# A change to a kernel

A Trainium2 kernel in raw Bass. Each change is traced through the code before it is run; then its result is given, and at the end why.

## The inputs

The reference program's inputs, by name, type and shape:

~~~text
x: float32 [2, 1024, 256]
ctx_1024: float32 [2, 77, 256]
g_xattn: float32 [1]
g_ffn: float32 [1]
L0_xattn_Wq: float32 [256, 256]
L0_xattn_bq: float32 [256]
L0_xattn_Wk: float32 [256, 256]
L0_xattn_bk: float32 [256]
L0_xattn_Wv: float32 [256, 256]
L0_xattn_bv: float32 [256]
L0_xattn_Wo: float32 [256, 256]
L0_xattn_bo: float32 [256]
L0_ffn_router_w: float32 [8, 256]
L0_ffn_w1: float32 [8, 256, 1024]
L0_ffn_b1: float32 [8, 1024]
L0_ffn_w2: float32 [8, 1024, 256]
L0_ffn_b2: float32 [8, 256]
~~~

## The kernel

This version passes the check below.

~~~python
from contextlib import ExitStack
import numpy as np
import concourse.bass as bass
from concourse import mybir
ALU = mybir.AluOpType
ACT = mybir.ActivationFunctionType
F32 = mybir.dt.float32
BF16 = mybir.dt.bfloat16
FP16 = mybir.dt.float16
I32 = mybir.dt.int32
U32 = mybir.dt.uint32
AX_X = mybir.AxisListType.X
P = 128
B = 2
T = 1024
N = B * T
D = 256
DH = D // P
H = 16
HD = D // H
HH = H // DH
L = 77
E = 8
F = 1024
FT = F // P
CAP = -(-3 * N // (2 * E))
CT = CAP // P
NCH = N // P
CB = T // P
KT = -(-HH * L // P)
KW = KT * P
W = DH * KW
NT = DH * KT
EPS = 1e-5
PIECES = ((0, 4), (4, NT))
COARSE = 4
FINE = 2
GENERAL = 32
LIMIT = 1e-10
GUESS = (0.0497, -0.1, 0.22)
C_ID = 0
C_TRI = C_ID + P
C_ONE = C_TRI + P
C_HEAD = C_ONE + P
C_IND = C_HEAD + HH
C_IOTA = C_IND + NT * H
C_REV = C_IOTA + E
C_BASE = C_REV + E
C_ROW = C_BASE + E
C_ALL = C_ROW + 1
def constants():
    c = np.zeros((P, C_ALL), np.float32)
    neg = np.zeros((2 * H, W), np.float32)
    r = np.arange(P)
    c[:, C_ID:C_ID + P] = np.eye(P)
    c[:, C_TRI:C_TRI + P] = r[:, None] < r[None, :]
    c[:, C_ONE:C_ONE + P] = 1
    c[:, C_HEAD:C_HEAD + HH] = r[:, None] // HD == np.arange(HH)
    hk = np.arange(KW)
    head = np.where(hk < HH * L, hk // L, -1)
    sel = (np.arange(L)[:, None] == np.where(head >= 0, hk % L, -1)).astype(np.float32)
    for g in range(DH):
        hg = np.where(head >= 0, head + g * HH, -1)
        ind = hg.reshape(KT, P).T[:, :, None] == np.arange(H)
        c[:, C_IND + g * KT * H:C_IND + (g + 1) * KT * H] = ind.reshape(P, KT * H)
        neg[:, g * KW:(g + 1) * KW] = np.where(hg[None, :] == np.arange(2 * H)[:, None] % H, -1, 0)
    c[:, C_IOTA:C_IOTA + E] = np.arange(E)
    c[:, C_REV:C_REV + E] = E - np.arange(E)
    c[:, C_BASE:C_BASE + E] = np.arange(E) * CAP
    c[:, C_ROW] = E * CAP + r
    return {"cst": c, "sel": sel, "neg": neg}
class Link:
    def __init__(self, eng, sem):
        self.eng, self.sem, self.n, self.base = eng, sem, 0, 0
    def at(self, base):
        self.base, self.n = base, 0
    def __call__(self, ins):
        self.n += 1
        ins.then_inc(self.sem, 1)
        self.eng.wait_ge(self.sem, self.base + self.n)
def flamingo_layer(nc, x_d, ctx_d, gx_d, gf_d, wq_d, bq_d, wk_d, bk_d, wv_d, bv_d, wo_d, bo_d,
                   rw_d, w1_d, b1_d, w2_d, b2_d, cst_d, sel_d, neg_d, out_d):
    with ExitStack() as ctx:
        def sb(name, shape, dt=F32):
            return ctx.enter_context(nc.sbuf_tensor(name, shape, dt))
        def psum(name, shape, dt=F32):
            return ctx.enter_context(nc.psum_tensor(name, shape, dt))
        def sem(name):
            return ctx.enter_context(nc.semaphore(name))
        def sems(name, n=B):
            return [sem(f"{name}{i}") for i in range(n)]
        cst = sb("cst", [P, C_ALL])
        ident = cst[:, C_ID:C_ID + P]
        identb = sb("identb", [P, P], BF16)
        trib = sb("trib", [P, P], BF16)
        onesb = sb("onesb", [P, P], BF16)
        ones_row = cst[0:1, C_ONE:C_ONE + P]
        ind32 = cst[:, C_IND:C_IND + NT * H].rearrange("p (t h) -> p t h", t=NT)
        indb = sb("indb", [P, NT, H], BF16)
        indh = sb("indh", [P, NT, H], FP16)
        negb = sb("negb", [P, W], BF16)
        nega = sb("nega", [P, W], BF16)
        wq = sb("wq", [P, DH, D])
        wk = sb("wk", [P, DH, D])
        wv = sb("wv", [P, DH, D])
        wo = sb("wo", [P, DH, D])
        rows = sb("rows", [8, P])
        bcol = sb("bcol", [P, 4])
        bqs = sb("bqs", [P, DH])
        bvr = sb("bvr", [1, D])
        bob = sb("bob", [P, D])
        gcol = sb("gcol", [P, 2])
        tg = sb("tg", [P, 2])
        eps = sb("eps", [P, 1])
        rw = sb("rw", [E, D])
        rwT = sb("rwT", [P, DH, E])
        b1r = sb("b1r", [E * FT, P])
        b1T = sb("b1T", [P, E * FT])
        cx = sb("cx", [L, B, D])
        cxT = sb("cxT", [P, B, DH, L])
        sel = sb("sel", [L, KW])
        neg32 = sb("neg32", [2 * H, W])
        vs = sb("vs", [L, B, D])
        kT = sb("kT", [P, B, DH, L])
        ksum = sb("ksum", [P, B * DH])
        KB = sb("KB", [P, B, W])
        VB = sb("VB", [P, B, NT, P])
        x = sb("x", [P, NCH, D])
        x1 = sb("x1", [P, NCH, D])
        stats = sb("stats", [P, NCH, 6])
        mv = sb("mv", [P, NCH, 2])
        sd = sb("sd", [P, NCH])
        rs = sb("rs", [P, NCH])
        xn = sb("xn", [P, B, D])
        xnT = sb("xnT", [P, B, DH, P])
        qT = sb("qT", [P, DH, N])
        r16 = sb("r16", [P, B, W], BF16)
        msk = sb("msk", [P, B, W], BF16)
        rlo = sb("rlo", [P, B, W], FP16)
        r32 = sb("r32", [P, B, W])
        flag = sb("flag", [P, 2])
        flagi = sb("flagi", [1, 1], I32)
        off = sb("off", [P, B, H])
        cnt = sb("cnt", [P, B, H])
        step = sb("step", [P, B, H])
        rest = sb("rest", [P, B, H])
        parts = sb("parts", [P, B, 2 * H], BF16)
        partsT = sb("partsT", [P, B, P], BF16)
        oT = sb("oT", [P, B, DH, P])
        lg = sb("lg", [P, NCH, E])
        lmax = sb("lmax", [P, NCH])
        oh = sb("oh", [P, NCH, E])
        ohb = sb("ohb", [P, NCH, E], BF16)
        t3 = sb("t3", [P, NCH, E])
        t2 = sb("t2", [P, NCH])
        pos = sb("pos", [P, NCH])
        base = sb("base", [P, NCH])
        kept = sb("kept", [P, NCH])
        gate = sb("gate", [P, NCH])
        dstf = sb("dstf", [P, NCH])
        dsti = sb("dsti", [P, NCH], I32)
        srci = sb("srci", [P, NCH], I32)
        w1 = sb("w1", [P, 2, DH, F])
        w2 = sb("w2", [P, 2, FT, D])
        b2b = sb("b2b", [P, 2, D])
        bufr = sb("bufr", [P, 2, CT, D])
        bufT = sb("bufT", [P, 2, DH, CAP])
        hT = sb("hT", [P, FT, CAP])
        eo = sb("eo", [P, 2, CT, D])
        yg = qT[:].rearrange("p g n -> p (g n)").rearrange("p (c d) -> p c d", c=NCH)
        buf_d = nc.dram_tensor("dispatch_rows", [E * CAP + P, D], F32).ap()
        eo_d = nc.dram_tensor("expert_rows", [E * CAP, D], F32).ap()
        S = [psum(f"S{s}", [P, 3 * 512]) for s in range(B)]
        X = [psum(f"X{s}", [P, 512]) for s in range(B)]
        XT = [X[s][0:2 * H, 64:128].bitcast(BF16) for s in range(B)]
        s_cst = sem("s_cst")
        s_x = sems("s_x", 4)
        s_wk = sem("s_wk")
        s_w = sem("s_w")
        s_sel = sem("s_sel")
        s_neg = sem("s_neg")
        s_kb = sem("s_kb")
        s_small = sem("s_small")
        s_ctx = sem("s_ctx")
        s_zero = sem("s_zero")
        s_zsrc = sem("s_zsrc")
        s_vl = sem("s_vl")
        s_al = sem("s_al")
        s_vs = sem("s_vs")
        s_tg = sem("s_tg")
        s_xb = sem("s_xb")
        s_bob = sem("s_bob")
        s_smT = sem("s_smT")
        s_smc = sem("s_smc")
        s_cxT = sem("s_cxT")
        s_cxc = sem("s_cxc")
        s_kp = sem("s_kp")
        s_kc = sem("s_kc")
        s_vp = sem("s_vp")
        s_sp = sem("s_sp")
        s_vc = sem("s_vc")
        s_sd = sem("s_sd")
        s_var = sem("s_var")
        s_xn = sems("s_xn")
        s_xt = sems("s_xt")
        s_xc = sems("s_xc")
        s_qp = sems("s_qp")
        s_qc = sems("s_qc")
        s_n2 = sems("s_n2")
        s_n2p = sems("s_n2p")
        s_n2t = sems("s_n2t")
        s_n2c = sems("s_n2c")
        s_lgp = sems("s_lgp")
        s_lgc = sems("s_lgc")
        s_ohb = sem("s_ohb")
        s_pos = sem("s_pos")
        s_sh = sem("s_sh")
        s_ex = sem("s_ex")
        s_idx = sem("s_idx")
        s_disp = sem("s_disp")
        s_w1 = sems("s_w1")
        s_w2 = sems("s_w2")
        s_b2 = sems("s_b2")
        s_buf = sems("s_buf")
        s_bt = sem("s_bt")
        s_btc = sem("s_btc")
        s_h = sem("s_h")
        s_ge = sem("s_ge")
        s_eo = sem("s_eo")
        s_flp = sem("s_flp")
        s_fls = sem("s_fls")
        s_flag = sem("s_flag")
        s_eoc = sem("s_eoc")
        s_eod = sems("s_eod")
        s_yg = sems("s_yg", 4)
        s_fin = sem("s_fin")
        s_out = sem("s_out")
        class Attention:
            def __init__(self, name, steps):
                self.general, self.steps = name == "g", steps
                self.score = sems(name + "_score")
                self.relu = sems(name + "_relu")
                self.mask = sems(name + "_mask")
                self.sum = sems(name + "_sum")
                self.step = sems(name + "_step")
                self.stT = sems(name + "_stT")
                self.stc = sems(name + "_stc")
                self.fin = sems(name + "_fin")
                self.res = sems(name + "_res")
                self.o = sems(name + "_o")
                self.oc = sems(name + "_oc")
                self.y = sems(name + "_y")
                self.x1 = sems(name + "_x1")
                self.st = sem(name + "_st")
                self.link = sem(name + "_link")
                self.SC = 2 * (steps + 1)
                self.MK = 2 * (steps - (not self.general))
                self.SM = steps + 1
            def masked(self, k):
                return self.general or k > 0
            def fine(self, k):
                return self.general or k >= COARSE
            def rows(self, k):
                return 2 * H if self.fine(k) else H
            def masks(self, k):
                return 2 * k if self.general else 2 * (k - 1)
            def loop(self, eng, body):
                if self.general:
                    with eng.Fori(0, self.steps) as k:
                        body(k)
                else:
                    for k in range(self.steps):
                        body(k)
        first = Attention("a", COARSE + FINE)
        general = Attention("g", GENERAL)
        def unless_converged(eng):
            eng.wait_ge(s_flag, 1)
            return eng.If(eng.value_load(flagi[0:1, 0:1], min_val=0, max_val=1) > 0)
        block = ctx.enter_context(nc.Block())
        halves = lambda w: w.rearrange("(k p) n -> p k n", p=P)
        one = lambda ap, n: ap.rearrange("(a n) -> a n", a=1)
        @block.sync
        def _(sp):
            for s in range(2):
                sp.sem_inc(s_eod[s], 16)
            x_v = x_d.rearrange("(c p) d -> p c d", p=P)
            sp.dma_start(cst[:], cst_d).then_inc(s_cst, 16)
            sp.dma_start(wk[:], halves(wk_d)).then_inc(s_wk, 16)
            for k in range(4):
                sp.dma_start(x[:, 4 * k:4 * k + 4, :], x_v[:, 4 * k:4 * k + 4, :]).then_inc(s_x[k], 16)
            sp.dma_start(wq[:], halves(wq_d)).then_inc(s_w, 16)
            sp.dma_start(wo[:], halves(wo_d)).then_inc(s_w, 16)
            sp.wait_ge(s_zsrc, 1)
            half = CAP * E // 2
            for k in range(2):
                sp.dma_start(buf_d[k * half:(k + 1) * half, :].rearrange("(p r) d -> p (r d)", p=P),
                             x1[:, 0:half // P, :].rearrange("p c d -> p (c d)")).then_inc(s_zero, 16)
            def load_w1(e, s):
                sp.dma_start(w1[:, s], w1_d[bass.ds(e, 1)].rearrange("a (k p) f -> p (a k) f", p=P)).then_inc(s_w1[s], 16)
            def load_w2(e, s):
                sp.dma_start(w2[:, s], w2_d[bass.ds(e, 1)].rearrange("a (k p) d -> p (a k) d", p=P)).then_inc(s_w2[s], 16)
                sp.dma_start(b2b[:, s, :], b2_d[bass.ds(e, 1), :].to_broadcast([P, D])).then_inc(s_b2[s], 16)
            def load_rows(e, s):
                sp.dma_start(bufr[:, s], buf_d[bass.ds(e * CAP, CAP), :].rearrange("(c p) d -> p c d", p=P)).then_inc(s_buf[s], 16)
            for s in range(2):
                load_w1(s, s)
                load_w2(s, s)
            sp.wait_ge(s_disp, 16 * NCH)
            for s in range(2):
                load_rows(s, s)
            def store(e, s):
                sp.wait_ge(s_eoc, CT * (e + 2))
                sp.dma_start(eo_d[bass.ds(e * CAP, CAP), :].rearrange("(c p) d -> p c d", p=P), eo[:, s]).then_inc(s_eod[s], 16)
            with sp.Fori(0, E // 2 - 1) as i:
                for s in range(2):
                    e = 2 * i + s
                    sp.wait_ge(s_bt, e + 1)
                    load_rows(e + 2, s)
                    sp.wait_ge(s_h, FT * (e + 1))
                    load_w1(e + 2, s)
                    store(e, s)
                    load_w2(e + 2, s)
            for s in range(2):
                store(E - 2 + s, s)
            for k in range(4):
                sp.wait_ge(s_fin, 4 * (k + 1))
                sp.dma_start(out_d.rearrange("(c p) d -> p c d", p=P)[:, 4 * k:4 * k + 4, :],
                             x1[:, 4 * k:4 * k + 4, :]).then_inc(s_out, 16)
            sp.wait_ge(s_out, 64)
        @block.gpsimd
        def _(gp):
            nc.gpsimd.memset(KB[:], 0.0).then_inc(s_kb, 1)
            nc.gpsimd.memset(x1[:, 0:CAP * E // 2 // P, :], 0.0).then_inc(s_zsrc, 1)
            gp.wait_ge(s_bob, 1)
            with gp.Fori(0, CB) as i:
                for s in range(B):
                    c = i + CB * s
                    gp.wait_ge(s_xn[s], i + 1)
                    nc.gpsimd.tensor_tensor(x[:, bass.ds(c, 1), :], x[:, bass.ds(c, 1), :], bob[:].unsqueeze(1), ALU.add).then_inc(s_xb, 1)
            gp.wait_ge(s_zero, 32)
            for s in range(B):
                gp.wait_ge(s_n2p[s], CB + 1)
            gp.wait_ge(s_idx, 1)
            for c in range(NCH):
                gp.indirect_dma_start(out=buf_d, out_offset=bass.IndirectOffsetOnAxis(ap=dsti[:, c:c + 1], axis=0),
                                      in_=x[:, c, :], in_offset=None).then_inc(s_disp, 16)
            for s in range(2):
                gp.wait_ge(s_eod[s], 16 * (E // 2 + 1))
            for c in range(NCH):
                gp.indirect_dma_start(out=yg[:, c, :], out_offset=None, in_=eo_d,
                                      in_offset=bass.IndirectOffsetOnAxis(ap=srci[:, c:c + 1], axis=0)).then_inc(s_yg[c // 4], 16)
        @block.scalar
        def _(act):
            for s in range(B):
                act.sem_inc(s_qc[s], 1)
                act.sem_inc(s_n2p[s], 1)
                for q in (first, general):
                    act.sem_inc(q.relu[s], q.SC)
            act.sem_inc(s_ge, FT)
            act.dma_start(cx[:], ctx_d.rearrange("b l d -> l b d")).then_inc(s_ctx, 16)
            for dst, src in ((rows[0:2, :], bq_d.rearrange("(g p) -> g p", p=P)),
                             (rows[2:4, :], bk_d.rearrange("(g p) -> g p", p=P)),
                             (rw[:], rw_d),
                             (b1r[:], b1_d.rearrange("e (f p) -> (e f) p", p=P)),
                             (bvr[:], one(bv_d, D)),
                             (gcol[:, 0:1], one(gx_d, 1).to_broadcast([P, 1])),
                             (gcol[:, 1:2], one(gf_d, 1).to_broadcast([P, 1])),
                             (bob[:], one(bo_d, D).to_broadcast([P, D]))):
                act.dma_start(dst, src).then_inc(s_small, 16)
            act.dma_start(wv[:], halves(wv_d)).then_inc(s_w, 16)
            act.dma_start(sel[:], sel_d).then_inc(s_sel, 16)
            act.dma_start(neg32[:], neg_d).then_inc(s_neg, 16)
            act.wait_ge(s_cxT, 1)
            nc.scalar.copy(cxT[:].rearrange("p b k l -> p (b k l)"), X[1][:, 0:B * DH * L]).then_inc(s_cxc, 1)
            act.wait_ge(s_small, 16 * 8)
            nc.scalar.activation(tg[:], gcol[:], ACT.Tanh).then_inc(s_tg, 1)
            act.wait_ge(s_vp, 1)
            nc.scalar.copy(vs[:].rearrange("l b d -> l (b d)"), S[1][0:L, 0:B * D]).then_inc(s_vs, 1)
            act.wait_ge(s_var, 1)
            nc.scalar.activation(sd[:], mv[:, :, 1], ACT.Sqrt, bias=eps[:, 0:1]).then_inc(s_sd, 1)
            def turned_input(i, s):
                act.wait_ge(s_xt[s], i + 2)
                nc.scalar.copy(xnT[:, s].rearrange("p k t -> p (k t)"), X[s][:, 0:D]).then_inc(s_xc[s], 1)
            def queries(i, s):
                act.wait_ge(s_qp[s], i + 1)
                nc.scalar.activation(qT[:, 0, bass.ds(i * P + T * s, P)], S[s][:, 0:P], ACT.Identity,
                                     bias=bqs[:, 0:1], scale=HD ** -0.5)
                nc.scalar.activation(qT[:, 1, bass.ds(i * P + T * s, P)], S[s][:, P:2 * P], ACT.Identity,
                                     bias=bqs[:, 1:2], scale=HD ** -0.5).then_inc(s_qc[s], 1)
            for s in range(B):
                turned_input(0, s)
            with act.Fori(0, CB - 1) as i:
                for s in range(B):
                    queries(i, s)
                    turned_input(i + 1, s)
            for s in range(B):
                queries(CB - 1, s)
            def attend(q):
                def relu(i, s, k, out):
                    for n, (a, b) in enumerate(PIECES):
                        act.wait_ge(q.score[s], q.SC * i + 2 * k + n + 1)
                        nc.scalar.activation(out[:, s, a * P:b * P], S[s][:, a * P:b * P], ACT.Relu).then_inc(q.relu[s], 1)
                with act.Fori(0, CB) as i:
                    def step(k):
                        for s in range(B):
                            relu(i, s, k, r16)
                    q.loop(act, step)
                    for s in range(B):
                        relu(i, s, q.steps, r32)
                    for s in range(B):
                        act.wait_ge(q.o[s], i + 1)
                        nc.scalar.copy(oT[:, s].rearrange("p g t -> p (g t)"), S[s][:, 512:512 + D]).then_inc(q.oc[s], 1)
            attend(first)
            with unless_converged(act):
                attend(general)
            act.wait_ge(s_var, 2)
            nc.scalar.activation(sd[:], mv[:, :, 1], ACT.Sqrt, bias=eps[:, 0:1]).then_inc(s_sd, 1)
            with act.Fori(0, CB) as i:
                for s in range(B):
                    act.wait_ge(s_n2t[s], i + 2)
                    nc.scalar.copy(xnT[:, s].rearrange("p k t -> p (k t)"), X[s][:, 0:D]).then_inc(s_n2c[s], 1)
                    act.wait_ge(s_n2[s], i + 1)
                    nc.scalar.copy(x[:, bass.ds(i + CB * s, 1), :], xn[:, s:s + 1, :]).then_inc(s_n2p[s], 1)
            act.wait_ge(s_sh, 1)
            nc.scalar.activation(t3[:].rearrange("p c e -> p (c e)"), t3[:].rearrange("p c e -> p (c e)"), ACT.Exp).then_inc(s_ex, 1)
            with act.Fori(0, E) as e:
                for f in range(FT):
                    act.wait_ge(s_h, FT * e + f + 1)
                    nc.scalar.activation(hT[:, f, :], S[0][:, (f % 2) * 512:(f % 2) * 512 + CAP], ACT.Gelu,
                                         bias=b1T[:, bass.ds(FT * e + f, 1)]).then_inc(s_ge, 1)
        @block.vector
        def _(dve):
            for s in range(B):
                dve.sem_inc(s_lgc[s], 1)
                for q in (first, general):
                    dve.sem_inc(q.x1[s], 1)
                    dve.sem_inc(q.res[s], 1)
            dve.sem_inc(s_btc, DH)
            dve.sem_inc(s_eoc, CT)
            link = Link(dve, s_vl)
            nc.vector.memset(eps[:], EPS)
            nc.vector.memset(off[:], 0.0)
            nc.vector.memset(nega[:], 0.0)
            nc.vector.memset(negb[:], 0.0)
            link(nc.vector.memset(partsT[:], 0.0))
            dve.wait_ge(s_cst, 16)
            nc.vector.tensor_copy(identb[:], ident)
            nc.vector.tensor_copy(trib[:], cst[:, C_TRI:C_TRI + P])
            nc.vector.tensor_copy(onesb[:], cst[:, C_ONE:C_ONE + P])
            nc.vector.tensor_copy(indb[:], ind32)
            link(nc.vector.tensor_copy(indh[:], ind32))
            def norm_scales():
                for c in range(NCH):
                    ins = nc.vector.bn_aggr(mv[:, c, :], stats[:, c, :])
                ins.then_inc(s_var, 1)
            for k in range(4):
                dve.wait_ge(s_x[k], 16)
                for c in range(4 * k, 4 * k + 4):
                    ins = nc.vector.bn_stats(stats[:, c, :], x[:, c, :])
            link(ins)
            norm_scales()
            dve.wait_ge(s_smT, 1)
            nc.vector.tensor_copy(bcol[:], X[0][:, 0:4])
            nc.vector.tensor_copy(rwT[:].rearrange("p k e -> p (k e)"), X[0][:, 8:8 + DH * E])
            link(nc.vector.tensor_copy(b1T[:], X[0][:, 64:64 + E * FT]))
            nc.vector.tensor_scalar(bqs[:], bcol[:, 0:DH], HD ** -0.5, None, ALU.mult).then_inc(s_smc, 1)
            dve.wait_ge(s_kp, 1)
            for n in range(B * DH):
                b, g = divmod(n, DH)
                ins = nc.vector.tensor_scalar(kT[:, b, g, :], S[0][:, n * P:n * P + L], bcol[:, DH + g:DH + g + 1], None,
                                              ALU.add, ALU.add, accum_out=ksum[:, n:n + 1])
            link(ins)
            link(nc.vector.tensor_scalar(ksum[:], ksum[:], 1.0 / L, None, ALU.mult))
            for n in range(B * DH):
                b, g = divmod(n, DH)
                ins = nc.vector.tensor_scalar(kT[:, b, g, :], kT[:, b, g, :], ksum[:, n:n + 1], None, ALU.subtract)
            ins.then_inc(s_kc, 1)
            dve.wait_ge(s_kc, 1)
            dve.wait_ge(s_kb, 1)
            for n in range(B * DH):
                b, g = divmod(n, DH)
                nc.vector.tensor_tensor(KB[:, b, g * KW:g * KW + HH * L].rearrange("p (h l) -> p h l", h=HH),
                                        kT[:, b, g, :].unsqueeze(1).to_broadcast([P, HH, L]),
                                        cst[:, C_HEAD:C_HEAD + HH].unsqueeze(2).to_broadcast([P, HH, L]), ALU.mult)
            for g in range(DH):
                dve.wait_ge(s_sp, g + 1)
                for b in range(B):
                    ins = nc.vector.tensor_tensor(
                        VB[:, b, g * KT:(g + 1) * KT, :].rearrange("p t (h d) -> p t h d", d=HD),
                        S[g][:, 0:KT * D].rearrange("p (t b h d) -> p t b h d", b=B, d=HD, h=HH)[:, :, b],
                        ind32[:, g * KT:(g + 1) * KT, g * HH:(g + 1) * HH].unsqueeze(3).to_broadcast([P, KT, HH, HD]), ALU.mult)
            ins.then_inc(s_vc, 1)
            dve.wait_ge(s_tg, 1)
            nc.vector.tensor_scalar(bob[:], bob[:], tg[:, 0:1], None, ALU.mult).then_inc(s_bob, 1)
            dve.wait_ge(s_neg, 16)
            nc.vector.tensor_copy(negb[0:2 * H, :], neg32[:])
            link(nc.vector.tensor_copy(nega[0:H, :], neg32[0:H, :]))
            dve.wait_ge(s_sd, 1)
            link(nc.vector.reciprocal(rs[:], sd[:]))
            with dve.Fori(0, CB) as i:
                for s in range(B):
                    c = i + CB * s
                    dve.wait_ge(s_xt[s], i + 1)
                    nc.vector.tensor_scalar(xn[:, s:s + 1, :], x[:, bass.ds(c, 1), :], mv[:, bass.ds(c, 1), 0:1].squeeze(2),
                                            rs[:, bass.ds(c, 1)], ALU.subtract, ALU.mult).then_inc(s_xn[s], 1)
            def attend(q):
                link = Link(dve, q.link)
                fine_links, coarse_links, guess_links, end_links = 3, 2, 1, 2
                per_chunk = B * (end_links + (q.steps * fine_links if q.general else
                                              guess_links + (COARSE - 1) * coarse_links + FINE * fine_links))
                def mask(i, s, k, n):
                    if not q.masked(k):
                        return
                    cols = slice(PIECES[n][0] * P, PIECES[n][1] * P)
                    dve.wait_ge(q.relu[s], q.SC * (i + 1) + 2 * k + n + 1)
                    ins = nc.vector.tensor_scalar(msk[:, s, cols], r16[:, s, cols], 0.0, None, ALU.is_gt)
                    if q.fine(k):
                        ins = nc.vector.scalar_tensor_tensor(rlo[:, s, cols], S[s][:, cols], 0.0, r16[:, s, cols],
                                                             ALU.max, ALU.subtract)
                    ins.then_inc(q.mask[s], 1)
                def newton(i, s, k, before):
                    link.at(per_chunk * i + before)
                    dve.wait_ge(q.sum[s], q.SM * i + k + 1)
                    total, count = X[s][:, 0:H], X[s][:, H:2 * H]
                    if not q.masked(k):
                        link(nc.vector.tensor_scalar(step[:, s, :], total, GUESS[0], GUESS[1], ALU.mult, ALU.add))
                        nc.vector.tensor_scalar(parts[:, s, 0:H], step[:, s, :], GUESS[2], None, ALU.min).then_inc(q.step[s], 1)
                    else:
                        link(nc.vector.tensor_scalar(cnt[:, s, :], count, 1.0, None, ALU.max))
                        link(nc.vector.reciprocal(cnt[:, s, :], cnt[:, s, :]))
                        if not q.fine(k):
                            nc.vector.scalar_tensor_tensor(parts[:, s, 0:H], total, -1.0, cnt[:, s, :],
                                                           ALU.add, ALU.mult).then_inc(q.step[s], 1)
                        else:
                            nc.vector.scalar_tensor_tensor(parts[:, s, 0:H], total, -1.0, cnt[:, s, :], ALU.add, ALU.mult)
                            link(nc.vector.scalar_tensor_tensor(step[:, s, :], total, -1.0, cnt[:, s, :], ALU.add, ALU.mult))
                            nc.vector.tensor_tensor(parts[:, s, H:2 * H], step[:, s, :], parts[:, s, 0:H],
                                                    ALU.subtract).then_inc(q.step[s], 1)
                    return link.n
                def turned(i, s, k):
                    dve.wait_ge(q.stT[s], q.steps * i + k + 1)
                    nc.vector.tensor_copy(partsT[0:q.rows(k), s, :], XT[s][0:q.rows(k), :]).then_inc(q.stc[s], 1)
                with dve.Fori(0, CB) as i:
                    if q.general:
                        with dve.Fori(0, q.steps) as k:
                            for s in range(B):
                                mask(i, s, k, 0)
                                mask(i, s, k, 1)
                                assert newton(i, s, k, B * fine_links * k + fine_links * s) == fine_links
                                turned(i, s, k)
                        before = B * fine_links * q.steps
                    else:
                        before = 0
                        for k in range(q.steps):
                            for s in range(B):
                                mask(i, s, k, 1)
                                before += newton(i, s, k, before)
                                if (s, k) != (B - 1, q.steps - 1):
                                    mask(i, 1 - s, k + s, 0)
                                turned(i, s, k)
                    link.at(per_chunk * i + before)
                    for s in range(B):
                        dve.wait_ge(q.relu[s], q.SC * (i + 2))
                        nc.vector.tensor_copy(r16[:, s, :], r32[:, s, :]).then_inc(q.fin[s], 1)
                    for s in range(B):
                        dve.wait_ge(q.fin[s], 2 * i + 1)
                        nc.vector.tensor_tensor(rlo[:, s, :], r32[:, s, :], r16[:, s, :], ALU.subtract).then_inc(q.fin[s], 1)
                    for s in range(B):
                        c = i + CB * s
                        dve.wait_ge(q.y[s], i + 1)
                        if not q.general:
                            dve.wait_ge(s_xb, B * i + s + 1)
                        nc.vector.scalar_tensor_tensor(x1[:, bass.ds(c, 1), :], S[s][:, 1024:1024 + D].unsqueeze(1), tg[:, 0:1],
                                                       x[:, bass.ds(c, 1), :], ALU.mult, ALU.add).then_inc(q.x1[s], 1)
                    for s in range(B):
                        dve.wait_ge(q.sum[s], q.SM * (i + 1))
                        nc.vector.tensor_scalar(step[:, s, :], X[s][:, 0:H], -1.0, None, ALU.add).then_inc(q.res[s], 1)
                    for s in range(B):
                        c = i + CB * s
                        dve.wait_ge(q.x1[s], i + 2)
                        nc.vector.bn_stats(stats[:, bass.ds(c, 1), :].squeeze(1), x1[:, bass.ds(c, 1), :].squeeze(1)).then_inc(q.st, 1)
                    for s in range(B):
                        dve.wait_ge(q.res[s], i + 2)
                        link(nc.vector.tensor_tensor(rest[:, s, :], step[:, s, :], step[:, s, :], ALU.mult))
                        link(nc.vector.tensor_tensor(off[:, s, :], off[:, s, :], rest[:, s, :], ALU.max))
                    assert q.general or link.n + before == per_chunk
                dve.wait_ge(q.st, NCH)
            dve.wait_ge(s_zero, 32)
            attend(first)
            link(nc.vector.tensor_reduce(out=flag[:, 0:1], in_=off[:].rearrange("p b h -> p (b h)"), axis=AX_X, op=ALU.max))
            nc.vector.tensor_scalar(flag[:, 1:2], flag[:, 0:1], LIMIT, None, ALU.is_gt).then_inc(s_flp, 1)
            dve.wait_ge(s_fls, 1)
            nc.vector.tensor_scalar(flagi[:], X[0][0:1, 0:1], 1.0, None, ALU.min).then_inc(s_flag, 1)
            with unless_converged(dve):
                attend(general)
            norm_scales()
            dve.wait_ge(s_sd, 2)
            link(nc.vector.reciprocal(rs[:], sd[:]))
            def norm(i, s):
                c = i + CB * s
                dve.wait_ge(s_n2t[s], i + 1)
                dve.wait_ge(s_n2p[s], i + 1)
                nc.vector.tensor_scalar(xn[:, s:s + 1, :], x1[:, bass.ds(c, 1), :], mv[:, bass.ds(c, 1), 0:1].squeeze(2),
                                        rs[:, bass.ds(c, 1)], ALU.subtract, ALU.mult).then_inc(s_n2[s], 1)
            def logits(i, s):
                dve.wait_ge(s_lgp[s], i + 1)
                nc.vector.tensor_copy(lg[:, bass.ds(i + CB * s, 1), :], S[s][:, 0:E].unsqueeze(1)).then_inc(s_lgc[s], 1)
            for s in range(B):
                norm(0, s)
            with dve.Fori(0, CB - 1) as i:
                for s in range(B):
                    norm(i + 1, s)
                    logits(i, s)
            for s in range(B):
                logits(CB - 1, s)
            for s in range(B):
                dve.wait_ge(s_lgc[s], CB + 1)
            wide = lambda ap: ap.unsqueeze(2).to_broadcast([P, NCH, E])
            each = lambda c: cst[:, c:c + E].unsqueeze(1).to_broadcast([P, NCH, E])
            link(nc.vector.tensor_reduce(out=lmax[:], in_=lg[:], axis=AX_X, op=ALU.max))
            nc.vector.tensor_tensor(t3[:], lg[:], wide(lmax[:]), ALU.subtract).then_inc(s_sh, 1)
            link(nc.vector.tensor_tensor(oh[:], lg[:], wide(lmax[:]), ALU.is_equal))
            link(nc.vector.tensor_tensor(oh[:], oh[:], each(C_REV), ALU.mult))
            link(nc.vector.tensor_reduce(out=t2[:], in_=oh[:], axis=AX_X, op=ALU.max))
            link(nc.vector.tensor_tensor(oh[:], wide(t2[:]), each(C_REV), ALU.is_equal))
            nc.vector.tensor_copy(ohb[:], oh[:]).then_inc(s_ohb, 1)
            dve.wait_ge(s_ex, 1)
            link(nc.vector.tensor_reduce(out=t2[:], in_=t3[:], axis=AX_X, op=ALU.add))
            link(nc.vector.reciprocal(gate[:], t2[:]))
            link(nc.vector.tensor_scalar(gate[:], gate[:], tg[:, 1:2], None, ALU.mult))
            link(nc.vector.tensor_tensor(t3[:], oh[:], each(C_BASE), ALU.mult))
            link(nc.vector.tensor_reduce(out=base[:], in_=t3[:], axis=AX_X, op=ALU.add))
            dve.wait_ge(s_pos, 1)
            link(nc.vector.tensor_tensor(t3[:], X[0][:, 0:NCH * E].rearrange("p (c e) -> p c e", e=E), oh[:], ALU.mult))
            link(nc.vector.tensor_reduce(out=pos[:], in_=t3[:], axis=AX_X, op=ALU.add))
            link(nc.vector.tensor_scalar(kept[:], pos[:], float(CAP), None, ALU.is_lt))
            link(nc.vector.tensor_tensor(gate[:], gate[:], kept[:], ALU.mult))
            link(nc.vector.tensor_tensor(dstf[:], base[:], pos[:], ALU.add))
            link(nc.vector.tensor_scalar(dstf[:], dstf[:], cst[:, C_ROW:C_ROW + 1], None, ALU.subtract))
            link(nc.vector.tensor_tensor(dstf[:], dstf[:], kept[:], ALU.mult))
            link(nc.vector.tensor_scalar(dsti[:], dstf[:], cst[:, C_ROW:C_ROW + 1], None, ALU.add))
            link(nc.vector.tensor_scalar(pos[:], pos[:], float(CAP - 1), None, ALU.min))
            nc.vector.tensor_tensor(srci[:], base[:], pos[:], ALU.add).then_inc(s_idx, 1)
            with dve.Fori(0, E // 2) as i:
                for s in range(2):
                    e = 2 * i + s
                    dve.wait_ge(s_bt, e + 1)
                    for k in range(DH):
                        nc.vector.tensor_copy(bufT[:, s, k, :], X[k][:, 0:CAP]).then_inc(s_btc, 1)
                    dve.wait_ge(s_b2[s], 16 * i + 16)
                    dve.wait_ge(s_eod[s], 16 * (i + 1))
                    for t in range(CT):
                        dve.wait_ge(s_eo, CT * e + t + 1)
                        nc.vector.tensor_tensor(eo[:, s, t, :], S[1][:, 512 * t:512 * t + D], b2b[:, s, :], ALU.add).then_inc(s_eoc, 1)
            for k in range(4):
                dve.wait_ge(s_yg[k], 64)
                for c in range(4 * k, 4 * k + 4):
                    nc.vector.scalar_tensor_tensor(x1[:, c, :], yg[:, c, :], gate[:, c:c + 1], x1[:, c, :],
                                                   ALU.mult, ALU.add).then_inc(s_fin, 1)
        @block.tensor
        def _(pe):
            mm = nc.tensor.matmul
            def acc(out, lhsT, rhs, first):
                return mm(out, lhsT, rhs, start=first, stop=True, skip_group_check=True)
            for s in range(B):
                pe.sem_inc(s_xt[s], 1)
                pe.sem_inc(s_n2t[s], 1)
            pe.wait_ge(s_cst, 16)
            pe.wait_ge(s_ctx, 16)
            for b in range(B):
                for k in range(DH):
                    n = b * DH + k
                    last = nc.tensor.transpose(X[1][:, n * L:(n + 1) * L], cx[:, b, k * P:(k + 1) * P], ident[0:L, 0:L])
            last.then_inc(s_cxT, 1)
            pe.wait_ge(s_small, 16 * 8)
            nc.tensor.transpose(X[0][:, 0:4], rows[0:4, :], ident[0:4, 0:4])
            for k in range(DH):
                nc.tensor.transpose(X[0][:, 8 + k * E:8 + (k + 1) * E], rw[:, k * P:(k + 1) * P], ident[0:E, 0:E])
            nc.tensor.transpose(X[0][:, 64:64 + E * FT], b1r[:], ident[0:E * FT, 0:E * FT]).then_inc(s_smT, 1)
            pe.wait_ge(s_cxc, 1)
            pe.wait_ge(s_wk, 16)
            for n in range(B * DH):
                b, g = divmod(n, DH)
                for k in range(DH):
                    last = mm(S[0][:, n * P:n * P + L], wk[:, k, g * P:(g + 1) * P], cxT[:, b, k, :], start=k == 0, stop=k == DH - 1)
            last.then_inc(s_kp, 1)
            pe.wait_ge(s_w, 48)
            for b in range(B):
                out = S[1][0:L, b * D:(b + 1) * D]
                for k in range(DH):
                    mm(out, cxT[:, b, k, :], wv[:, k, :], start=k == 0, stop=False)
                last = mm(out, ones_row[:, 0:L], bvr[:], start=False, stop=True)
            last.then_inc(s_vp, 1)
            pe.wait_ge(s_kc, 1)
            pe.wait_ge(s_vs, 1)
            pe.wait_ge(s_sel, 16)
            for g in range(DH):
                for t in range(KT):
                    last = mm(S[g][:, t * D:(t + 1) * D].rearrange("p (b c) -> p b c", b=B), sel[:, t * P:(t + 1) * P],
                              vs[:, :, g * P:(g + 1) * P], start=True, stop=True)
                last.then_inc(s_sp, 1)
            pe.wait_ge(s_smc, 1)
            pe.wait_ge(s_vc, 1)
            def turn_input(i, s):
                pe.wait_ge(s_xn[s], i + 1)
                for k in range(DH):
                    last = nc.tensor.transpose(X[s][:, k * P:(k + 1) * P], xn[:, s, k * P:(k + 1) * P], ident)
                last.then_inc(s_xt[s], 1)
            def queries(i, s):
                pe.wait_ge(s_xc[s], i + 1)
                pe.wait_ge(s_qc[s], i + 1)
                for g in range(DH):
                    for k in range(DH):
                        last = mm(S[s][:, g * P:(g + 1) * P], wq[:, k, g * P:(g + 1) * P], xnT[:, s, k, :],
                                  start=k == 0, stop=k == DH - 1)
                last.then_inc(s_qp[s], 1)
            for s in range(B):
                turn_input(0, s)
            with pe.Fori(0, CB - 1) as i:
                for s in range(B):
                    queries(i, s)
                    turn_input(i + 1, s)
            for s in range(B):
                queries(CB - 1, s)
            for s in range(B):
                pe.wait_ge(s_qc[s], CB + 1)
            def attend(q):
                def scores(i, s):
                    pe.wait_ge(q.relu[s], q.SC * (i + 1))
                    pe.wait_ge(q.x1[s], i + 1)
                    for a, b in PIECES:
                        for t in range(a, b):
                            last = acc(S[s][:, t * P:(t + 1) * P], KB[:, s, t * P:(t + 1) * P],
                                       qT[:, t // KT, bass.ds(i * P + T * s, P)], t % 4 == 0)
                        last.then_inc(q.score[s], 1)
                def add(out, s, part, ind, n, first=False):
                    for t in range(*PIECES[n]):
                        last = acc(out, part[:, s, t * P:(t + 1) * P], ind[:, t, :], first and t == 0)
                    return last
                def sums(i, s, k):
                    if q.general or k == 0:
                        pe.wait_ge(q.res[s], i + 1)
                    for n in range(2):
                        pe.wait_ge(q.relu[s], q.SC * (i + 1) + 2 * k + n + 1)
                        last = add(X[s][:, 0:H], s, r16, indb, n, n == 0)
                        if q.masked(k):
                            pe.wait_ge(q.mask[s], q.MK * i + q.masks(k) + n + 1)
                            last = add(X[s][:, H:2 * H], s, msk, indb, n)
                        if q.fine(k):
                            last = add(X[s][:, 0:H], s, rlo, indh, n)
                    last.then_inc(q.sum[s], 1)
                def result_sums(i, s):
                    pe.wait_ge(q.fin[s], 2 * i + 2)
                    for n in range(2):
                        add(X[s][:, 0:H], s, r16, indb, n, n == 0)
                        last = add(X[s][:, 0:H], s, rlo, indh, n)
                    last.then_inc(q.sum[s], 1)
                def turn(i, s, k):
                    pe.wait_ge(q.step[s], q.steps * i + k + 1)
                    nc.tensor.transpose(XT[s][0:q.rows(k), :], parts[:, s, 0:q.rows(k)], identb[:]).then_inc(q.stT[s], 1)
                def move(i, s, k):
                    neg = negb if q.fine(k) else nega
                    pe.wait_ge(q.stc[s], q.steps * i + k + 1)
                    for a, b in PIECES:
                        for t in range(a, b):
                            last = acc(S[s][:, t * P:(t + 1) * P], neg[:, t * P:(t + 1) * P], partsT[:, s, :], False)
                        last.then_inc(q.score[s], 1)
                def keep_warm(s, n):
                    for _ in range(n):
                        mm(X[s][:, 128:512], identb[:], negb[:, 0:512 - 128], start=True, stop=True)
                with pe.Fori(0, CB) as i:
                    for s in range(B):
                        scores(i, s)
                    def step(k):
                        sums(i, 0, k)
                        keep_warm(1, 0)
                        turn(i, 0, k)
                        sums(i, 1, k)
                        move(i, 0, k)
                        keep_warm(0, 0)
                        turn(i, 1, k)
                        move(i, 1, k)
                    q.loop(pe, step)
                    for s in range(B):
                        pe.wait_ge(q.relu[s], q.SC * (i + 2))
                        for t in range(NT):
                            g = t // KT
                            last = acc(S[s][:, 512 + g * P:512 + (g + 1) * P], VB[:, s, t, :], r32[:, s, t * P:(t + 1) * P], t == 0)
                        last.then_inc(q.o[s], 1)
                    for s in range(B):
                        result_sums(i, s)
                    for s in range(B):
                        pe.wait_ge(q.oc[s], i + 1)
                        for g in range(DH):
                            last = mm(S[s][:, 1024:1024 + D], oT[:, s, g, :], wo[:, g, :], start=g == 0, stop=g == DH - 1)
                        last.then_inc(q.y[s], 1)
                for s in range(B):
                    pe.wait_ge(q.x1[s], CB + 1)
                    pe.wait_ge(q.res[s], CB + 1)
            attend(first)
            pe.wait_ge(s_flp, 1)
            mm(X[0][:, 0:1], cst[:, C_ONE:C_ONE + P], flag[:, 1:2], start=True, stop=True).then_inc(s_fls, 1)
            with unless_converged(pe):
                attend(general)
            def turn_normed(i, s):
                pe.wait_ge(s_n2[s], i + 1)
                for k in range(DH):
                    last = nc.tensor.transpose(X[s][:, k * P:(k + 1) * P], xn[:, s, k * P:(k + 1) * P], ident)
                last.then_inc(s_n2t[s], 1)
            def logits(i, s):
                pe.wait_ge(s_n2c[s], i + 1)
                pe.wait_ge(s_lgc[s], i + 1)
                for k in range(DH):
                    last = mm(S[s][:, 0:E], xnT[:, s, k, :], rwT[:, k, :], start=k == 0, stop=k == DH - 1)
                last.then_inc(s_lgp[s], 1)
            for s in range(B):
                turn_normed(0, s)
            with pe.Fori(0, CB - 1) as i:
                for s in range(B):
                    logits(i, s)
                    turn_normed(i + 1, s)
            for s in range(B):
                logits(CB - 1, s)
            pe.wait_ge(s_ohb, 1)
            for s in range(B):
                pe.wait_ge(s_lgc[s], CB + 1)
            acc(X[0][:, 0:NCH * E], trib[:], ohb[:].rearrange("p c e -> p (c e)"), True)
            for c in range(1, NCH):
                last = acc(X[0][:, c * E:NCH * E].rearrange("p (c e) -> p c e", e=E), onesb[:],
                           ohb[:, c - 1:c, :].to_broadcast([P, NCH - c, E]), False)
            last.then_inc(s_pos, 1)
            pe.wait_ge(s_idx, 1)
            def turn_rows(i, s):
                pe.wait_ge(s_buf[s], 16 * i + 16)
                pe.wait_ge(s_btc, DH * (2 * i + s + 1))
                for k in range(DH):
                    for t in range(CT):
                        last = nc.tensor.transpose(X[k][:, t * P:(t + 1) * P], bufr[:, s, t, k * P:(k + 1) * P], ident)
                last.then_inc(s_bt, 1)
            def up(i, s, f):
                e = 2 * i + s
                if f == 0:
                    pe.wait_ge(s_w1[s], 16 * i + 16)
                    pe.wait_ge(s_btc, DH * (e + 2))
                if f >= 2:
                    pe.wait_ge(s_ge, FT * (e + 1) + f - 1)
                else:
                    pe.wait_ge(s_ge, FT * (e + 1))
                for k in range(DH):
                    last = mm(S[0][:, (f % 2) * 512:(f % 2) * 512 + CAP], w1[:, s, k, f * P:(f + 1) * P], bufT[:, s, k, :],
                              start=k == 0, stop=k == DH - 1)
                last.then_inc(s_h, 1)
            def down(i, s, f):
                e = 2 * i + s
                if f == 0:
                    pe.wait_ge(s_w2[s], 16 * i + 16)
                    pe.wait_ge(s_eoc, CT * (e + 1))
                pe.wait_ge(s_ge, FT * (e + 1) + f + 1)
                for t in range(CT):
                    last = mm(S[1][:, 512 * t:512 * t + D], hT[:, f, t * P:(t + 1) * P], w2[:, s, f, :],
                              start=f == 0, stop=f == FT - 1)
                    if f == FT - 1:
                        last.then_inc(s_eo, 1)
            def expert(i, s, more):
                up(i, s, 0)
                for f in range(1, FT):
                    up(i, s, f)
                    down(i, s, f - 1)
                if more:
                    turn_rows(i + s, 1 - s)
                down(i, s, FT - 1)
            turn_rows(0, 0)
            with pe.Fori(0, E // 2 - 1) as i:
                for s in range(2):
                    expert(i, s, True)
            expert(E // 2 - 1, 0, True)
            expert(E // 2 - 1, 1, False)
_INPUTS = {
    "x": "x", "ctx_1024": "ctx", "g_xattn": "gx", "g_ffn": "gf",
    "L0_xattn_Wq": "wq", "L0_xattn_bq": "bq", "L0_xattn_Wk": "wk", "L0_xattn_bk": "bk",
    "L0_xattn_Wv": "wv", "L0_xattn_bv": "bv", "L0_xattn_Wo": "wo", "L0_xattn_bo": "bo",
    "L0_ffn_router_w": "rw", "L0_ffn_w1": "w1", "L0_ffn_b1": "b1", "L0_ffn_w2": "w2", "L0_ffn_b2": "b2",
}
def kernel(**inputs):
    import concourse.bacc as bacc
    from concourse.bass_utils import run_bass_kernel_spmd
    nc = bacc.Bacc("TRN2", target_bir_lowering=False, num_devices=1)
    arrays, args = {}, []
    for name, short in _INPUTS.items():
        a = np.ascontiguousarray(inputs[name])
        if name == "x":
            a = a.reshape(N, D)
        arrays[f"{short}_dram"] = a
    for name, a in constants().items():
        arrays[f"{name}_dram"] = a
    for name, a in arrays.items():
        args.append(nc.dram_tensor(name, a.shape, mybir.dt.from_np(a.dtype), kind="ExternalInput").ap())
    args.append(nc.dram_tensor("out_dram", (N, D), F32, kind="ExternalOutput").ap())
    flamingo_layer(nc, *args)
    r = run_bass_kernel_spmd(nc, [arrays], core_ids=[0])
    return r.results[0]["out_dram"].reshape(B, T, D)
~~~

## The check

Each version is built for the chip and then run in the instruction-level simulator with its race detector on. The run must end, and the outputs must be finite and agree with the reference within bounds. A version can fail by a data race, a semaphore race, a deadlock, NaN or inf, wrong values, a read of memory that it has not written, or a refusal by the build. The simulator fills memory that was never written with NaN and refuses most reads of bytes that still belong to an earlier tile. The race detector takes semaphore waits and drains, with what follows from them, as order. Queue order serves between TensorE's matmuls and transposes, except in the row-tile case below; on another engine it does not order a compute instruction's write after an earlier compute instruction's read, whatever the distance. It also counts as data races, when nothing orders them, two engines on one PSUM bank and 32-partition quadrant, reads included; two matmuls from different row tiles of one tiling mode into one bank and quadrant; and two Pool instructions in which different Q7 cores both read or both write the same 16 partitions, the cores being counted from each operand's start partition. A wait on an engine's compute instruction covers its earlier compute instructions. Most reads of SBUF or PSUM bytes last written under another tensor's name are refused, padding included.

## Change 1, to the kernel above

~~~diff
--- before.py
+++ after.py
@@ -728,6 +728,7 @@
                 def scores(i, s):
                     pe.wait_ge(q.relu[s], q.SC * (i + 1))
                     pe.wait_ge(q.x1[s], i + 1)
+                    pe.wait_ge(q.res[s], i + 1)
                     for a, b in PIECES:
                         for t in range(a, b):
                             last = acc(S[s][:, t * P:(t + 1) * P], KB[:, s, t * P:(t + 1) * P],
@@ -738,8 +739,6 @@
                         last = acc(out, part[:, s, t * P:(t + 1) * P], ind[:, t, :], first and t == 0)
                     return last
                 def sums(i, s, k):
-                    if q.general or k == 0:
-                        pe.wait_ge(q.res[s], i + 1)
                     for n in range(2):
                         pe.wait_ge(q.relu[s], q.SC * (i + 1) + 2 * k + n + 1)
                         last = add(X[s][:, 0:H], s, r16, indb, n, n == 0)
@@ -773,11 +772,11 @@
                         scores(i, s)
                     def step(k):
                         sums(i, 0, k)
-                        keep_warm(1, 0)
+                        keep_warm(1, 2)
                         turn(i, 0, k)
                         sums(i, 1, k)
                         move(i, 0, k)
-                        keep_warm(0, 0)
+                        keep_warm(0, 1)
                         turn(i, 1, k)
                         move(i, 1, k)
                     q.loop(pe, step)
~~~

### Trace

1. The diff, hunk by hunk.
- Hunk 1: `scores` gains `pe.wait_ge(q.res[s], i + 1)`. It touches `q.res[s]` and the writes to `S[s]`.
- Hunk 2: `sums` loses the same wait. It touches `X[s][:, 0:2H]`.
- Hunk 3: `keep_warm(1, 2)` after `sums(i, 0, k)` and `keep_warm(0, 1)` after `move(i, 0, k)`. These are `start=True` matmuls into `X[s][:, 128:512]` that read `identb` and `negb[:, 0:384]`.

2. The moved wait. `q.res[s]` starts at 1 from `dve.sem_inc(q.res[s], 1)` and gains 1 per chunk from `tensor_scalar(step, X[s][:, 0:H], -1.0 ...)`. Can `res[s] >= i + 1` be met before `scores(i, s)`? At i=0 the preset meets it. At i=1 it needs DVE's chunk-0 read, which needs `q.sum[s] >= SM`. That count comes from `result_sums(0, s)`, already issued on PE. At i=7 it needs 8 and depends only on chunk 6. There is no cycle. `scores(i, s)` precedes every `sums(i, s, k)` on the PE queue, so X[s] stays guarded. It is now also guarded for `keep_warm(1, 2)` at k=0, which comes before `sums(i, 1, 0)`.

3. Operands. The output is fp32 PSUM with 384 columns, bytes 512 to 2048 of the one bank that X[s] occupies. Both inputs are bf16, with 128 contraction rows. `negb` is memset in full, then rows 0:32 are copied. `identb` is copied from `cst`. Both writes precede the `s_xn` increments on DVE, and PE waits for those in `turn_input`, so the reads are ordered and the bytes are written.

4. `keep_warm(1, 2)` writes all four quadrants of bank X[1]. The other engines on that bank are DVE `newton(i,1,k-1)` (columns 0:32), DVE `turned(i,1,k-1)` (XT, columns 64:128), the DVE result read, and ACT's earlier copies.
- For k ≥ 1, `move(i,1,k-1)` has waited on `q.stc[1] >= steps*i + k`. That is the increment of `turned(i,1,k-1)`, which covers the earlier `newton` as well.
- For k=0, step 2's wait covers the result read of chunk i-1.
- For i=0, `pe.wait_ge(s_qc[s], CB + 1)` covers ACT's `turned_input` copies.

Could a DVE read start while the warm matmul still runs? `newton(i,1,k)` waits for `q.sum[1]` from `sums(i,1,k)`, which is issued later on PE. The Trainium skill, "PSUM — Partial Sum Buffer", states that matmuls start and complete in program order, so this read follows the warm writes.

5. `keep_warm(0, 1)` writes bank X[0] after `move(i,0,k)`. That call waited on `q.stc[0] >= steps*i + k + 1`: 1 at i=0, k=0; 22 at i=3, k=3; 48 at i=7, k=5. `turned(i,0,k)` and `newton(i,0,k)` are therefore complete. The next DVE reads of X[0] are `newton(i,0,k+1)`, gated by `sums(i,0,k+1)`, and the result read, gated by `result_sums(i,0)`. Both are later on PE. ACT touches only S during `attend`. No pair on this bank is left unordered.

6. Written-bits. The same PSUM page warns that a start matmul clears the bits of the whole bank, with no error, and breaks any group still open there. Is a group open in X at either point? Each `sums` opens with `add(..., n == 0)` at t=0 and finishes all its accumulation inside the call. The count columns H:2H rely on that same start having cleared their bits. `keep_warm(1, 2)` lies between `sums(i,1,k-1)` and `sums(i,1,k)`, and `keep_warm(0, 1)` between two sums on X[0] or before `result_sums`, which starts afresh. The long-lived group is the `move` accumulation with start False, and it lives in S[s], which occupies other banks. The data in columns 0:128 is not overwritten.

7. Row tiles. The warm matmuls use 128 rows, as do the `add` matmuls. The transpose in `turn` contracts over the 128 partitions of `parts`. All of them start at partition 0, so no two row tiles meet in one bank.

8. Values and later users. The product of `identb` and `negb` holds only 0 and -1, so it is finite. Do later reads of columns 128:512 see it?
- `turn_normed` rewrites columns 0:256 before ACT copies them.
- `turn_rows` rewrites 0:384, since CAP = ceil(6144/16) = 384.
- The position matmul uses 0:128 with start True.
- The flag matmul comes after the waits `res >= CB + 1`.

No reader consumes the warm output.

9. The general path. The same PE body runs inside `Fori` with the same `stc` and `res` logic, with steps = 32. The removed per-step `res` wait repeated the value i+1, which `scores` now meets. At i=0, DVE's read of the flag in `X[0][0:1, 0:1]` precedes `s_flag`, which PE waits on in `unless_converged`. The warm matmuls increment no semaphore, so all counts are unchanged.

10. Weighing. No step found a fault. The riskiest new access is `keep_warm(1, 2)` at k=0 against DVE's result read of bank X[1] in the previous chunk. It is closed by `pe.wait_ge(q.res[s], i + 1)` in `scores`. The second risk, the bit clearing, falls between groups. This version is expected to pass.

Verdict before the run: it passes the check (chance of passing: 91 in 100).

### Result

The version passed the check.

## Why change 1 passed

A near version failed with a data race:

~~~text
PsumBankConflict: PSUM bank conflict (core 0): PE WRITE(X1) and the earlier DVE READ(X1) both use PSUM bank 7, partitions 0-31, and nothing orders them: the earlier instruction is DVE instruction #173 and engine PE is only synchronized with DVE instructions through #172.
Prior Instruction I-1122 : DVE TensorScalarPtr wait:S[a_sum1]>=R[DVE_tmp_1117] out=[dt.float32@step_set+16:[[32, 128], [1, 16]]] in=[dt.float32@X1_set:[[512, 128], [1, 16]], -1] op0=AluOpType.add reverse0=False op1=AluOpType.bypass reverse1=False apply_transpose=False is_tensor_scalar_addr=False is_scalar_tensor_tensor=False is_tensor_tensor_scan=False negate_second_output=False  update:S[a_res1]++1
[cut]
~~~

From that version to this one:

~~~diff
--- before.py
+++ after.py
@@ -729,4 +729,5 @@
                     pe.wait_ge(q.relu[s], q.SC * (i + 1))
                     pe.wait_ge(q.x1[s], i + 1)
+                    pe.wait_ge(q.res[s], i + 1)
                     for a, b in PIECES:
                         for t in range(a, b):
@@ -739,6 +740,4 @@
                     return last
                 def sums(i, s, k):
-                    if q.general or k == 0:
-                        pe.wait_ge(q.res[s], i + 1)
                     for n in range(2):
                         pe.wait_ge(q.relu[s], q.SC * (i + 1) + 2 * k + n + 1)
~~~

The exposed access is `keep_warm(1, 2)` at k=0. It writes `X[1][:, 128:512]` after `sums(i, 0, 0)` and before `sums(i, 1, 0)`. At the end of the previous chunk DVE reads `X[s][:, 0:H]` for s=0, then s=1, each with `then_inc(q.res[s], 1)`. The columns are disjoint but the bank is shared. The deciding rule comes from the Trainium skill, "PSUM — Partial Sum Buffer": two engines on one bank and quadrant collide even at different addresses. The message agrees.

Within a chunk, the near version waited on `q.res[s]` only inside `sums`. At the k=0 warm matmuls PE had made that chunk's wait on `res[0]` alone. The message names the prior read I-1122, which updates `a_res1`, as DVE #173, with PE synchronized through #172, likely the `res[0]` read just ahead of it. The PE instruction is cut from the message; it is likely the first `keep_warm(1, 2)` matmul.

The original kernel had the same wait placement. There `keep_warm(1, 0)` issued nothing, so the first write to X[1] in a chunk came from `sums(i, 1, 0)`, behind its own wait.

Here `pe.wait_ge(q.res[s], i + 1)` stands in `scores`, which runs for both s before any step. At i=1 PE holds `res[1] >= 2` before the warm write. The pass is a simulator result; nothing printed shows a run on a chip.

The trace in hindsight. Steps 2 and 4 decided it: the wait in `scores` covers the previous chunk's read of X[1] before `keep_warm(1, 2)` at k=0. Step 10 named that read and the warm write as the riskiest pair, and the near version's message names the same read. The counts hold on recomputation: `stc[0]` 1, 22 and 48, CAP 384, bytes 512 to 2048. The pass agrees, for the simulator, with step 6's reading of the written bits, though the `general` branch, had it run, would have rewritten the first attention's result. Nothing printed shows that the `general` branch executed, so step 9 rests on the code alone.

To carry over. When filler matmuls are switched on in unused columns of a PSUM bank, check each against every other engine's last access to that bank, including the previous loop trip's. A wait that guarded the bank's old first writer must now come before the filler.
